# A change to a kernel

A Trainium2 kernel in raw Bass. Each change is traced through the code before it is run; then its result is given, and at the end why.

## The inputs

The reference program's inputs, by name, type and shape:

~~~text
x: float32 [4, 128, 512]
ctx_512: float32 [4, 2048, 256]
L0_xattn_Wq: float32 [512, 512]
L0_xattn_bq: float32 [512]
L0_xattn_Wk: float32 [256, 512]
L0_xattn_bk: float32 [512]
L0_xattn_Wv: float32 [256, 512]
L0_xattn_bv: float32 [512]
L0_attn_D: float32 [512]
L0_attn_Lambda_re: float32 [64]
L0_attn_Lambda_im: float32 [64]
L0_attn_log_dt: float32 [512]
L0_attn_W_re: float32 [512, 64]
L0_attn_W_im: float32 [512, 64]
L0_ffn_w_gate: float32 [512, 8]
L0_ffn_b_gate: float32 [8]
L0_ffn_W1: float32 [8, 512, 2048]
L0_ffn_b1: float32 [8, 2048]
L0_ffn_W2: float32 [8, 2048, 512]
L0_ffn_b2: float32 [8, 512]
~~~

## The kernel

This version passes the check below. Parts that the changes do not touch are left out, as marked.

~~~python
from contextlib import ExitStack
import concourse.bass as bass
from concourse import mybir
F32 = mybir.dt.float32
F32R = mybir.dt.float32r
I32 = mybir.dt.int32
U32 = mybir.dt.uint32
ALU = mybir.AluOpType
ACT = mybir.ActivationFunctionType
AX = mybir.AxisListType.X
P = 128
NB, LQ, D = 4, 128, 512
LK, DC = 2048, 256
NS = 64
NE, DM = 8, 2048
DCH, CCH, MCH = D // P, DC // P, DM // P
# ... lines 17 to 19 left out
AH, BL = 16, 8
HG = P // AH
MAXW = NE + (NB * LQ - NE) // P
HB_CH = 4
NB2 = 2
NSLOT = 8
# ... lines 26 to 32 stand in the diff
ROUND = 1.5 * 2.0 ** 23
TWO_PI = 6.283185307179586
# ... lines 35 to 46 stand in the diff
H_BANK, T_BANK, Y_BANK = (4, 5), (6, 7), 0
FILLS = [(S_BANK[d], ("wqk", d)) for d in range(DCH)]
FILLS += [((T0, T1, T2, O_BANK)[b], ("xnT", b)) for b in range(NB)]
FILLS += [(S_BANK[c], ("q", c)) for c in range(CCH)] + [(O_BANK, ("qb", 0))]
# ... lines 51 to 60 left out
FILLS += [(T1, ("uc", 0)), (T2, ("us", 0)), (T0, ("k2",)), (S_BANK[2], ("uc", 1)), (S_BANK[3], ("us", 1)),
# ... lines 62 to 64 left out
          (T1, ("lg", 2)), (T2, ("x2T", 3)), (T2, ("lg", 3)), (S_BANK[0], ("route",))]
FILLS += [(S_BANK[c], ("xs", c)) for c in range(DCH)]
FILL_NO = {}
FILL_COUNT = [0] * 8
for _bank, _what in FILLS:
    FILL_COUNT[_bank] += 1
    FILL_NO[_what] = (_bank, FILL_COUNT[_bank])
# ... lines 72 to 79 stand in the diff
        def sem(name):
            return stack.enter_context(nc.semaphore(name))
        bank = stack.enter_context(nc.psum_tensor("bank", [P, 8, 512], F32))
        def next_at():
# ... lines 84 to 90 stand in the diff
        hbuf = sb("hbuf", [P, 1024])
        late = sb("late", [P, 5 * D])
        kfreq = late[:, 0:2 * D].rearrange("p (k h) -> p k h", k=2)
        wri = late[:, 2 * D:4 * D].rearrange("p (k h) -> p k h", k=2)
        dt_sb = late[:, 4 * D:5 * D]
        xs_t = late[:].rearrange("p (c n) -> p c n", c=DCH)
        small = sb("small", [P, 1024])
        tab = sb("tab", [P, TABLE_COLS])
        cols = sb("cols", [P, COLS])
        icols = sb("icols", [P, 24], I32)
        def table(name):
            lo, hi = TABLES[name]
            return tab[:, lo:hi]
        ident, ones = table("ident"), table("ones")
# ... lines 105 to 108 left out
        b_tab = ring[:, 7, :].rearrange("p (b h) -> p b h", h=D)
        b_sin1 = ring[:, 6, :].rearrange("p (b h) -> p b h", h=D)
        k_parts = ring[:, 6, :].rearrange("p (b h) -> p b h", h=D)
        b_sin2 = work[:].rearrange("p (b h) -> p b h", h=D)
        xn2 = work[:, 0:2048].rearrange("p (b h) -> p b h", h=D)
        scratch = ring[:, 8:10, :].rearrange("p s n -> p (s n)")
        xn1 = scratch[:, 0:2048].rearrange("p (b h) -> p b h", h=D)
# ... lines 116 to 119 left out
        u_sb = scratch[:, 4096:6144].rearrange("p (b h) -> p b h", h=D)
# ... lines 121 to 124 left out
        def by_heads(v):
            return v.rearrange("p a h -> p (a h)").rearrange("p (g n) -> p g n", n=4 * HG)
        a_mags = [by_heads(v) for v in (u_sb, b_tab[:, 0:4, :], b_tab[:, 4:8, :], b_tab[:, 0:4, :])]
        def heads(v):
            return v.rearrange("p (g h) -> p g h", h=HG)
        def steps_of(first, last):
            return slice(HG * first, HG * last)
        wk_at = 4 * D - DCH * (DC + 1)
        wk_sb = late[:, wk_at:4 * D].rearrange("p (e c) -> p e c", e=DCH)
        spectra = [[half[:, i * D:(i + 1) * D] for i in range(4)] for half in (work[:, 2048:4096], probs)]
        bv_sb = scratch[0:1, 7168 + 2 * DC:8192]
        xn2_t = wri[:, 1, :].rearrange("p (c n) -> p c n", c=DCH)
# ... lines 137 to 149 stand in the diff
        x_lo = nc.alloc_sbuf_tensor_at("x_lo", [P, DCH, P], F32R, offset=work_at + 3584 * 4)
        h_hi = nc.alloc_sbuf_tensor_at("h_hi", [P, 2, HB_CH, P], F32R, offset=hbuf_at)
        h_lo = nc.alloc_sbuf_tensor_at("h_lo", [P, 2, HB_CH, P], F32R, offset=work_at + 1024 * 4)
        xn2_hi = [w_hi[:, 2 + b // 2, b % 2, :] for b in range(NB)]
        xn2_lo = [w_lo[:, 2 + b // 2, b % 2, :] for b in range(NB)]
        onehot = nc.alloc_sbuf_tensor_at("onehot", [P, NB, D], F32R, offset=work_at)
        _next = [0]
        def col(n):
            _next[0] += n
            assert _next[0] <= COLS
# ... lines 160 to 166 stand in the diff
        bkq_prod, bkq_sum = col(DCH), col(1)
        qbias, wqb, q_bk = col(3), col(DCH), col(NB)
        row_stats, nbias = col(2 * NB * NQ), col(NB)
        qmax, rsum = row_stats[:, 0:NB * NQ], row_stats[:, NB * NQ:]
        rmax, rmax_q, rtot = col(1), col(1), col(1)
        quarter = col(1)
        spare = row_stats
        logits = tab[:, TABLES["pick"][0]:TABLES["pick"][0] + NB * NE].rearrange("p (b e) -> p b e", e=NE)
        rt0 = TABLES["cos_f"][0]
        def route(i, n):
            return tab[:, rt0 + i:rt0 + i + n]
        lmax = route(0, 4)
        lsub = route(4, 32).rearrange("p (b e) -> p b e", e=NE)
        first = route(36, 32).rearrange("p (b e) -> p b e", e=NE)
# ... lines 181 to 187 stand in the diff
        cum9 = tab[:, rt1 + 40:rt1 + 49]
        slot_e = tab[:, rt1 + 57:rt1 + 89].rearrange("p (b e) -> p b e", e=NE)
        slot = tab[:, rt1 + 89:rt1 + 93]
        rt2 = TABLES["cos_t"][0]
# ... lines 192 to 198 left out
        row_i = icols[:, 17:21].bitcast(U32)
        wg_sb = sb("wg_sb", [P, DCH, NE])
        bg_sb = sb("bg_sb", [P, NE])
        d_sb = kfreq[0:1, 1, :]
        filled = [sem(f"bank{k}_filled") for k in range(8)]
        drained = [sem(f"bank{k}_drained") for k in range(8)]
        place_loaded = [sem(f"place{k}_loaded") for k in range(NSLOT)]
        params_loaded, tab_loaded, x_loaded = sem("params_loaded"), sem("tab_loaded"), sem("x_loaded")
        bkq_loaded = sem("bkq_loaded")
        qk_loaded, bv_loaded, wri_loaded = sem("qk_loaded"), sem("bv_loaded"), sem("wri_loaded")
        wv_loaded, gate_loaded, d_loaded = sem("wv_loaded"), sem("gate_loaded"), sem("d_loaded")
        bias_loaded = sem("bias_loaded")
        b2_loaded = [sem(f"b2_{i}_loaded") for i in range(NB2)]
        dve_step = sem("dve_step")
        dt_ready, step_mag_ready, step_ph_ready = sem("dt_ready"), sem("step_mag_ready"), sem("step_ph_ready")
        half_ready, zeros_ready = sem("half_ready"), sem("zeros_ready")
        a_mags_ready, b_mags_ready, a_mags_used = sem("a_mags_ready"), sem("b_mags_ready"), sem("a_mags_used")
        coarse_start = sem("coarse_start")
        a_phase_ready, b_phase_ready = sem("a_phase_ready"), sem("b_phase_ready")
        b_turned_ready = sem("b_turned_ready")
        turns_ready = sem("turns_ready")
        a_sin_ready, b_sin_ready = sem("a_sin_ready"), sem("b_sin_ready")
        b_tab_ready = sem("b_tab_ready")
        var_ready, rstd_ready = sem("var_ready"), sem("rstd_ready")
        xn1_ready, bkq_ready, rmax_ready = sem("xn1_ready"), sem("bkq_ready"), sem("rmax_ready")
        u_ready, xn2_ready = sem("u_ready"), sem("xn2_ready")
        xn2_hi_ready, xn2_lo_ready = sem("xn2_hi_ready"), sem("xn2_lo_ready")
        hot_ready, lsub_ready, lexp_ready = sem("hot_ready"), sem("lsub_ready"), sem("lexp_ready")
        windows_ready, rows_ready = sem("windows_ready"), sem("rows_ready")
        onehot_ready, pad_ready = sem("onehot_ready"), sem("pad_ready")
        x_hi_ready, xw_ready = sem("x_hi_ready"), sem("xw_ready")
        parts_used = sem("parts_used")
        hi_ready, lo_ready = sem("hi_ready"), sem("lo_ready")
        h_copied = [sem(f"h{p}_copied") for p in range(2)]
        t_filled = [sem(f"t{p}_filled") for p in range(2)]
        h_relu = [sem(f"h{p}_relu") for p in range(2)]
# ... lines 235 to 242 stand in the diff
            return j // NSLOT + (3 if weight_place(j) < NB else 1)
        def after_fill(eng, what):
            b, n = FILL_NO[what]
            eng.wait_ge(filled[b], n)
        def after_read(eng, what):
            b, n = FILL_NO[what]
            eng.wait_ge(drained[b], n)
        def may_fill(eng, what):
            b, n = FILL_NO[what]
            if n > 1:
                eng.wait_ge(drained[b], n - 1)
            return bank[:, b, :]
        def did_fill(ins, what):
            ins.then_inc(filled[FILL_NO[what][0]], 1)
        def may_read(eng, what):
            after_fill(eng, what)
            return bank[:, FILL_NO[what][0], :]
        def did_read(ins, what):
            ins.then_inc(drained[FILL_NO[what][0]], 1)
        def sorted_tokens(eng, c, copy):
            src = may_read(eng, ("xs", c))
# ... lines 264 to 267 left out
        def unit_of(e, n):
            what, i = BLOCKS[n // 2]
            return UNITS * e + (0 if what == "h" else 2) + i // 2
        def weight_part(e, n):
            what, i = BLOCKS[n // 2]
# ... lines 273 to 279 left out
        def wait_block(eng, w, what, i):
            back = i < 0
            n = 2 * BLOCKS.index((what, i % 4)) + 2
            eng.wait_ge(parts_used, PARTS * w + n + (0 if back else PARTS))
        def halved(n):
# ... lines 285 to 292 stand in the diff
        @block.sync
        def _(sp):
# ... lines 295 to 301 stand in the diff
                    .then_inc(place_loaded[2 * (b % 2)], 16)
            def load_context(b):
                sp.dma_start(ring[:, 2 * (b % 2) + 1, :], ctx[b].rearrange("(p k) c -> p (k c)", p=P)) \
                    .then_inc(place_loaded[2 * (b % 2) + 1], 16)
            load_turned(0)
            load_context(0)
            sp.dma_start(wv_sb, wv.rearrange("(c p) n -> p c n", p=P)).then_inc(wv_loaded, 16)
            load_turned(1)
            load_context(1)
            after_fill(sp, ("wqk", DCH - 1))
            sp.dma_start(wri, w_ri.rearrange("k n h -> n k h")).then_inc(wri_loaded, 16)
            sp.dma_start(d_sb, d_skip).then_inc(d_loaded, 16)
            after_fill(sp, ("q", CCH - 1))
            sp.dma_start(bv_sb, bv.rearrange("(o d) -> o d", o=1)).then_inc(bv_loaded, 16)
            after_fill(sp, ("s", 0, NQ - 1))
            load_turned(2)
            after_fill(sp, ("s", 1, NQ - 1))
            load_turned(3)
            after_fill(sp, ("pv", 0))
            load_context(2)
            after_fill(sp, ("pv", 1))
            load_context(3)
            def load_unit(j):
# ... lines 325 to 332 left out
                sp.dma_start(dst, src).then_inc(place_loaded[weight_place(j)], 16)
            for j in range(NSLOT):
                after_fill(sp, (("s", 2, NQ - 1), ("s", 3, NQ - 1), ("pv", 2), ("pv", 3), ("k1", K1 - 1), ("k1", K1 - 1),
                                ("k1", K1 - 1), ("k2",))[j])
                load_unit(j)
            sp.wait_ge(windows_ready, 1)
            last = [sp.value_load(win_i[0:1, e + 1:e + 2], min_val=0, max_val=MAXW) for e in range(NE)]
            def load_b2(e):
                sp.dma_start(b2_sb[e % NB2], b2[e].partition_broadcast(P)).then_inc(b2_loaded[e % NB2], 16)
            def next_b2(e):
                sp.wait_ge(y_added, last[e] + 1)
                sp.wait_ge(b2_loaded[e % NB2], 16 * (e // NB2 + 1))
                load_b2(e + NB2)
            after_fill(sp, ("xs", DCH - 1))
            for e in range(NB2):
                load_b2(e)
            for j in range(NSLOT, NE * UNITS):
                e, u = divmod(j - NSLOT, UNITS)
                if u == 0 and e > 0:
                    next_b2(e - 1)
                block = BLOCKS.index(("h" if u < 2 else "o", 2 * (u % 2) + 1))
                sp.wait_ge(parts_used, PARTS * last[e] + 2 * block + 2)
                sp.wait_ge(place_loaded[weight_place(j)], 16 * (weight_count(j) - 1))
# ... lines 356 to 365 stand in the diff
            act.dma_start(times_c, times).then_inc(params_loaded, 16)
            act.dma_start(bkq_sb, bkq.rearrange("(e p) k -> p e k", p=P)).then_inc(bkq_loaded, 16)
            act.dma_start(wg_sb[:], w_gate.rearrange("(c p) e -> p c e", p=P)).then_inc(gate_loaded, 16)
            act.dma_start(bg_sb[:], b_gate.partition_broadcast(P)).then_inc(gate_loaded, 16)
# ... lines 370 to 374 left out
            def turns(first, last):
                for i in range(first, last):
                    if i < AH:
                        dst, shift = a_tab[:, :, steps_of(i, i + 1)], phase_c[:, 0:1]
                    else:
                        dst, shift = heads(b_sin1[:, i - AH, :]), phase_c[:, 1:2]
                    ins = act.activation(dst, heads(dt_sb), ACT.Identity, scale=step_ph[:, i:i + 1], bias=shift)
                    if i % 2:
                        ins.then_inc(turns_ready, 1)
            def a_sines(i):
                act.wait_ge(a_phase_ready, 2 * i + 2)
                sines = a_tab[:, :, steps_of(max(4 * i, 1), 4 * i + 4)]
                act.activation(sines, sines, ACT.Sin, scale=-TWO_PI).then_inc(a_sin_ready, 1)
            def b_sines(i):
                act.wait_ge(b_turned_ready, 2 * i + 2)
                sines = b_sin1[:, max(4 * i, 1):4 * i + 4, :]
                act.activation(sines, sines, ACT.Sin, scale=-TWO_PI).then_inc(b_sin_ready, 1)
                act.wait_ge(half_ready, 2)
                sines = b_sin2[:, max(4 * i, 1):4 * i + 4, :]
                act.activation(sines, sines, ACT.Sin, scale=-TWO_PI, bias=quarter).then_inc(b_sin_ready, 1)
            def weights_copy(d):
                src = may_read(act, ("wqk", d))
                act.activation(wqk[:, d, :], src[:, 0:DC], ACT.Identity)
                if d == DCH - 1:
                    act.activation(qbias, src[:, DC + 4:DC + 7], ACT.Identity)
                did_read(act.activation(wqb[:, d:d + 1], src[:, DC:DC + 1], ACT.Identity), ("wqk", d))
            def turned_rows(b):
                src = may_read(act, ("xnT", b))
                did_read(act.activation(xn1_t[:, :, b * P:(b + 1) * P], src.rearrange("p (c n) -> p c n", c=DCH),
                                        ACT.Identity), ("xnT", b))
            turns(1, AH)
# ... lines 406 to 412 left out
            did_read(act.activation(q_t[:, 0, :], src, ACT.Identity, bias=qbias[:, 0:1]), ("q", 0))
            turns(AH + 1, AH + BL // 2)
            a_sines(1)
            a_sines(2)
            turns(AH + BL // 2, AH + BL)
# ... lines 418 to 427 left out
            def turned_gate_rows(b):
# ... lines 429 to 431 left out
                did_read(act.activation(xn2_t, src.rearrange("p (c n) -> p c n", c=DCH), ACT.Identity), ("x2T", b))
            def a_magnitudes(first, last):
                act.wait_ge(step_mag_ready, 1)
                for step in range(first, last):
# ... lines 436 to 439 left out
                    ins = act.activation(a_mags[i][:, :, steps_of(k, k + 1)], heads(dt_sb), ACT.Exp,
                                         scale=step_mag[:, step:step + 1])
                    if step % 4 == 3:
                        ins.then_inc(a_mags_ready, 1)
            def b_magnitudes(first, last):
                act.wait_ge(a_mags_used, 3 if first >= 4 else 4)
                for k in range(first, last):
                    if k == 0:
                        act.wait_ge(wri_loaded, 16)
                        act.activation(b_tab[0:NS, 0, :], wri[0:NS, 0, :], ACT.Identity)
                        ins = act.activation(b_tab[NS:P, 0, :], wri[NS:P, 1, :], ACT.Identity, scale=-1.0)
                    else:
                        ins = act.activation(b_tab[:, k, :], dt_sb, ACT.Exp, scale=step_mag[:, AH + k:AH + k + 1])
                    if k % 4 == 3:
                        ins.then_inc(b_mags_ready, 1)
            def turned_probs(b, j):
# ... lines 456 to 458 left out
                did_read(act.activation(probs_t[:, KPQ * j:KPQ * j + KPQ, :],
                                        src.rearrange("p (k n) -> p k n", k=KPQ), ACT.Identity),
# ... lines 461 to 506 left out
            did_read(act.activation(kfreq[:, 1, :], src, ACT.Identity), ("k3", 1))
            def rows_high(b):
                act.wait_ge(xn2_ready, b + 1)
                act.activation(xn2_hi[b], xn2[:, b, :], ACT.Identity).then_inc(xn2_hi_ready, 1)
# ... lines 511 to 519 left out
            for c in range(0, DCH, 2):
                sorted_tokens(act, c, lambda dst, src: act.activation(dst, src, ACT.Identity))
            def split_high(e, w, n):
                unit = unit_of(e, n)
                act.wait_ge(place_loaded[weight_place(unit)], 16 * weight_count(unit))
                act.wait_ge(parts_used, PARTS * (w + 1) + n - NSPLIT + 1)
                if n == 2:
                    after_fill(act, ("xs", DCH - 1))
                act.activation(w_hi[:, n % NSPLIT, :, :], weight_part(e, n), ACT.Identity).then_inc(hi_ready, 1)
# ... lines 529 to 535 stand in the diff
            def block_relu(e, w, k):
                block_may_relu(act, 0, w, k)
                for i in range(HB_CH):
                    m = 2 * HB_CH * k + i
                    ins = act.activation(hid[0][:, i * P:(i + 1) * P], bank[:, T_BANK[0], i * P:(i + 1) * P], ACT.Relu,
                                         bias=b1_sb[:, e, m:m + 1])
                ins.then_inc(h_relu[0], 1)
# ... lines 543 to 549 stand in the diff
            act.wait_ge(rows_sent, 32)
            for e in range(NE):
                with act.If(bounds[e] < bounds[e + 1]):
                    with act.Fori(bounds[e], bounds[e + 1]) as w:
                        for n in range(4):
                            split_high(e, w, n)
                        outputs_copy(w)
                        for n in range(4, 6):
                            split_high(e, w, n)
                        block_copy(w, 0)
                        for n in (7,):
                            split_high(e, w, n)
                        block_relu(e, w, 0)
                        block_high(w, 0)
                        for n in range(8, 10):
                            split_high(e, w, n)
                        block_high(w, 1)
# ... lines 567 to 577 stand in the diff
            steps = [0]
            def link(ins):
                steps[0] += 1
                ins.then_inc(dve_step, 1)
                dve.wait_ge(dve_step, steps[0])
            dve.memset(m_half, -0.5).then_inc(half_ready, 1)
            dve.memset(quarter, TWO_PI / 4).then_inc(half_ready, 1)
            dve.wait_ge(dt_ready, 2)
            dve.tensor_scalar(step_mag, step_l, decay, -1.0, ALU.mult, ALU.mult).then_inc(step_mag_ready, 1)
            dve.tensor_scalar(step_ph, step_l, lam_c[:, 1:2], 1.0 / TWO_PI, ALU.mult, ALU.mult) \
                .then_inc(step_ph_ready, 1)
            def phases(turns, whole, n, ready):
                dve.wait_ge(turns_ready, n)
                if n > 1:
                    dve.wait_ge(*((a_phase_ready, n - 1) if n <= AH // 2 + 1 else (b_phase_ready, n - AH // 2 - 1)))
                link(dve.tensor_scalar(whole, turns, ROUND, ROUND, ALU.add, ALU.subtract))
# ... lines 594 to 597 left out
            def b_phases(i):
                first, last = max(2 * i, 1), 2 * i + 2
                phases(b_sin1[:, first:last, :], round_v[:, 0:last - first, :], AH // 2 + i + 1, b_phase_ready)
            def b_turned(i):
                dve.wait_ge(b_phase_ready, i + 1)
                dve.wait_ge(rows_sent, 32)
                here = b_sin1[:, max(2 * i, 1):2 * i + 2, :]
                dve.scalar_tensor_tensor(out=b_sin2[:, max(2 * i, 1):2 * i + 2, :], in0=here, scalar=-0.25, in1=here,
                                         op0=ALU.is_lt, op1=ALU.add).then_inc(b_turned_ready, 1)
            norms = [0]
            def norm_stats(tiles):
                first = max(norms[0] - 1, 0) % NB
                norms[0] += 1
                for i, t in enumerate(tiles, first):
                    link(dve.bn_stats(bn6, x_sb[:, t, :]))
                    link(dve.bn_aggr(mv[:, 2 * i:2 * i + 2], bn6))
                var = mv.rearrange("p (t k) -> p t k", k=2)[:, first:first + len(tiles), 1:2]
                dve.tensor_scalar(var_eps[:, first:first + len(tiles)].unsqueeze(2), var, EPS, None, ALU.add) \
                    .then_inc(var_ready, 1)
                return norms[0], first
            def normalized(which, tiles, dst, ready):
                number, first = which
                dve.wait_ge(rstd_ready, number)
                for i, t in enumerate(tiles):
                    k = first + i
                    ins = dve.tensor_scalar(dst[i], x_sb[:, t, :], mv[:, 2 * k:2 * k + 1], rstd[:, k:k + 1],
                                            ALU.subtract, ALU.mult)
# ... lines 625 to 627 left out
            dve.wait_ge(x_loaded, 16)
            which = norm_stats(range(NB))
            dve.wait_ge(bkq_loaded, 16)
            link(dve.tensor_tensor(bkq_prod, bkq_sb[:, :, 0], bkq_sb[:, :, 1], ALU.mult))
            dve.tensor_reduce(bkq_sum, bkq_prod, AX, ALU.add).then_inc(bkq_ready, 1)
# ... lines 633 to 643 left out
            did_read(dve.tensor_scalar(q_t[:, 1, :], src, qbias[:, 1:2], None, ALU.add), ("q", 1))
# ... lines 645 to 648 left out
            did_read(dve.tensor_scalar(q_bk[:, 0:1], src[:, 0:1], qbias[:, 2:3], None, ALU.add), ("qb", 0))
# ... lines 650 to 652 left out
            def row_bias(b):
                link(dve.tensor_reduce(rmax, qmax[:, NQ * b:NQ * b + NQ], AX, ALU.max))
                link(dve.tensor_tensor(rmax_q, rmax, q_bk[:, b:b + 1], ALU.add))
                dve.tensor_tensor(nbias[:, b:b + 1], q_bk[:, b:b + 1], rmax_q, ALU.subtract).then_inc(rmax_ready, 1)
            def a_table(i):
# ... lines 658 to 660 left out
                rows = a_tab[:, :, steps_of(4 * i + first, 4 * i + 4)]
                dve.tensor_tensor(rows, rows, a_mags[i][:, :, steps_of(first, 4)], ALU.mult).then_inc(a_mags_used, 1)
            def fine(i):
                return slice(max(4 * i, 1), 4 * i + 4)
            def b_weighted(i, k):
# ... lines 666 to 668 left out
                return dve.tensor_tensor(sines, sines, wri[:, k, :].unsqueeze(1).to_broadcast([P, sines.shape[1], D]),
                                         ALU.mult)
            def b_sum(i):
                rows = fine(i)
                return dve.tensor_tensor(b_sin1[:, rows, :], b_sin1[:, rows, :], b_sin2[:, rows, :], ALU.add)
            def b_table(i):
                rows = fine(i)
                dve.wait_ge(b_mags_ready, 2 - i)
                dve.tensor_tensor(b_tab[:, rows, :], b_tab[:, rows, :], b_sin1[:, rows, :], ALU.mult) \
                    .then_inc(b_tab_ready, 1)
            def kernel_part(f):
                own = table("own").unsqueeze(1).unsqueeze(1).to_broadcast([P, 4, BL, HG])
                src = may_read(dve, ("k1", f)).rearrange("p (g b two h) -> p g b two h", g=4, b=BL, two=2)
# ... lines 682 to 684 left out
                dst = k_parts.rearrange("p b (g two h) -> p g b two h", two=2, h=HG)[:, g:g + 4, :, two, :]
                did_read(dve.tensor_tensor(dst, src[:, :, :, two, :], own, ALU.mult), ("k1", f))
# ... lines 687 to 692 left out
            def attention_out(b):
                src = may_read(dve, ("pv", b))
                link(dve.tensor_reduce(rtot, rsum[:, NQ * b:NQ * b + NQ], AX, ALU.add))
                link(dve.reciprocal(rtot, rtot))
# ... lines 697 to 747 left out
            link(ins)
# ... lines 749 to 761 left out
            link(ins)
# ... lines 763 to 767 left out
            link(b_weighted(0, 1))
# ... lines 769 to 776 left out
            link(ins)
# ... lines 778 to 780 left out
            link(b_weighted(1, 1))
            attention_out(2)
            link(b_sum(1))
# ... lines 784 to 812 left out
            def rows_low(b):
                dve.wait_ge(xn2_hi_ready, b + 1)
                dve.wait_ge(xn2_ready, b + 1)
                dve.tensor_tensor(xn2_lo[b], xn2[:, b, :], xn2_hi[b], ALU.subtract).then_inc(xn2_lo_ready, 1)
# ... lines 817 to 829 left out
            link(dve.tensor_reduce(lmax, logits, AX, ALU.max))
            link(dve.tensor_tensor(first, logits, per_e(lmax), ALU.is_equal))
            link(dve.tensor_tensor(first, first, table("rank_e").unsqueeze(1).to_broadcast([P, NB, NE]), ALU.mult))
            link(dve.tensor_reduce(fmax, first, AX, ALU.max))
            dve.tensor_tensor(hot, first, per_e(fmax), ALU.is_equal).then_inc(hot_ready, 1)
            dve.tensor_tensor(lsub, logits, per_e(lmax), ALU.subtract).then_inc(lsub_ready, 1)
            link(dve.memset(seq_before[:, 0, :], 0.0))
            src = may_read(dve, ("route",))
            ranks = src[:, 0:NB * NE].rearrange("p (b e) -> p b e", e=NE)
            seq_counts = src[:, NB * NE:2 * NB * NE].rearrange("p (b e) -> p b e", e=NE)
            for b in range(NB):
                link(dve.tensor_tensor(seq_before[:, b + 1, :], seq_before[:, b, :], seq_counts[:, b, :], ALU.add))
            counts = seq_before[:, NB, :]
            did_read(dve.tensor_tensor(slot_e, seq_before[:, 0:NB, :], ranks, ALU.add), ("route",))
            before = table("before_e").rearrange("p (e f) -> p e f", f=NE)
            link(dve.tensor_tensor(cum_prod, before, counts.unsqueeze(1).to_broadcast([P, NE + 1, NE]), ALU.mult))
            link(dve.tensor_reduce(off9, cum_prod, AX, ALU.add))
            dve.tensor_scalar(nwin, counts, P / 2 - 0.5, 1.0 / P, ALU.add, ALU.mult)
            after_read(dve, ("route",))
            link(dve.tensor_tensor(slot_e, slot_e, off9[:, 0:NE].unsqueeze(1).to_broadcast([P, NB, NE]), ALU.add))
            link(dve.tensor_tensor(slot_e, slot_e, hot, ALU.mult))
            link(dve.tensor_reduce(slot, slot_e, AX, ALU.add))
            link(dve.tensor_tensor(slot_k, slot.unsqueeze(2).to_broadcast([P, NB, NB]),
                                   table("blocks").unsqueeze(1).to_broadcast([P, NB, NB]), ALU.subtract))
            for b in range(NB):
                dve.tensor_tensor(onehot[:, b, :].rearrange("p (k s) -> p k s", k=NB),
                                  table("iota").unsqueeze(1).to_broadcast([P, NB, P]),
                                  slot_k[:, b, :].unsqueeze(2).to_broadcast([P, NB, P]), ALU.is_equal) \
                    .then_inc(onehot_ready, 1)
            link(dve.tensor_scalar(nwin, nwin, ROUND, None, ALU.add))
            link(dve.tensor_scalar(nwin, nwin, ROUND, None, ALU.subtract))
            link(dve.tensor_tensor(cum_prod, before, nwin.unsqueeze(1).to_broadcast([P, NE + 1, NE]), ALU.mult))
            link(dve.tensor_reduce(cum9, cum_prod, AX, ALU.add))
# ... lines 863 to 874 stand in the diff
            bounds.append(dve.value_load(win_i[0:1, 1:2], min_val=0, max_val=MAXW))
            offset = dve.value_load(off_i[0:1, 0:1], min_val=0, max_val=NB * P)
            for c in range(1, DCH, 2):
                sorted_tokens(dve, c, dve.tensor_copy)
# ... lines 879 to 882 left out
            def block_copy(w, k):
                block_may_copy(dve, 1, w, k)
                dve.tensor_copy(hid[1], bank[:, H_BANK[1], :]).then_inc(h_copied[1], 1)
            def block_relu(e, w, k):
                block_may_relu(dve, 1, w, k)
                for i in range(HB_CH):
                    m = HB_CH * (2 * k + 1) + i
                    ins = dve.tensor_scalar(hid[1][:, i * P:(i + 1) * P], bank[:, T_BANK[1], i * P:(i + 1) * P],
                                            b1_sb[:, e, m:m + 1], 0.0, ALU.add, ALU.max)
# ... lines 892 to 904 stand in the diff
                    offset = dve.value_load(off_i[0:1, e:e + 1], min_val=0, max_val=NB * P)
                with dve.If(bounds[e] < bounds[e + 1]):
                    with dve.Fori(bounds[e], bounds[e + 1]) as w:
                        x_win = xs_t[:, :, bass.ds(window_row(offset, w - bounds[e]), P)]
# ... lines 909 to 911 left out
                        for n in (0, 1, 2, 3, 4, 5, 7):
                            low_part(e, w, n)
                        block_copy(w, 0)
                        block_low(w, 0)
                        block_relu(e, w, 0)
                        for n in range(8, 10):
                            low_part(e, w, n)
                        block_low(w, 1)
# ... lines 920 to 933 stand in the diff
                tiles = slice(0, NB) if k == 1 else slice((k - 2) % NB, (k - 2) % NB + 1)
# ... lines 935 to 945 stand in the diff
            pool.wait_ge(half_ready, 1)
            for k in range(2 * NB + 1):
                inverse_root(k + 1)
# ... lines 949 to 970 stand in the diff
                return slice(c * P, (c + 1) * P)
            pe.wait_ge(qk_loaded, 32)
            for d in range(DCH):
# ... lines 974 to 1026 left out
            def probs_context(b, quarters=range(NQ)):
                for j in quarters:
# ... lines 1029 to 1031 left out
                    dst = bank[:, O_BANK, 0:DC]
# ... lines 1033 to 1037 left out
            def kernel_products(f):
                dst = may_fill(pe, ("k1", f))
                for i in range(4):
                    wide = 4 * (f % (K1 // 2)) + i
                    ins = pe.matmul(dst[:, i * P:(i + 1) * P], a_tab[:, 2 * wide + f // (K1 // 2), :],
                                    b_tab[:, :, 2 * HG * wide:2 * HG * (wide + 1)], start=True, stop=True)
                did_fill(ins, ("k1", f))
            def kernel_in_time():
# ... lines 1046 to 1050 left out
                pick = table("pick")
                for i in range(BL):
                    ins = pe.matmul(dst, pick[:, BL - 1 - i:BL - 1 - i + P], k_parts[:, i, :],
                                    start=False, stop=i == BL - 1)
                did_fill(ins, ("k2",))
            def kernel_in_frequency():
                after_read(pe, ("k2",))
                for i in range(2):
                    dst = may_fill(pe, ("k3", i))
                    did_fill(pe.matmul(dst, table(("cos_f", "sin_f")[i]), k_time, start=True, stop=True), ("k3", i))
# ... lines 1061 to 1075 left out
            def to_frequency(b):
                pe.wait_ge(u_ready, b + 1)
                for what, name in ((("uc", b), "cos_f"), (("us", b), "sin_f")):
                    dst = may_fill(pe, what)
                    did_fill(pe.matmul(dst, table(name), u_sb[:, b, :], start=True, stop=True), what)
            def to_time(b):
# ... lines 1082 to 1085 left out
                pe.matmul(dst, table("cos_t"), cos1, start=True, stop=False)
                pe.matmul(dst, table("cos_t"), cos2, start=False, stop=False)
                pe.matmul(dst, table("sin_t"), sin1, start=False, stop=False)
                did_fill(pe.matmul(dst, table("sin_t"), sin2, start=False, stop=True), ("y", b))
            def turn_gate_rows(b):
                pe.wait_ge(xn2_ready, b + 1)
                dst = may_fill(pe, ("x2T", b))
                for c in range(DCH):
                    ins = pe.transpose(dst[:, col_slice(c)], xn2[:, b, col_slice(c)], ident)
# ... lines 1095 to 1151 left out
            dst = may_fill(pe, ("route",))
            pe.wait_ge(hot_ready, 1)
            pe.matmul(dst[:, 0:NB * NE], table("earlier"), hot_2d, start=True, stop=True)
            ins = pe.matmul(dst[:, NB * NE:2 * NB * NE], ones, hot_2d, start=True, stop=True)
            did_fill(ins, ("route",))
# ... lines 1157 to 1164 left out
            def products(e, w, what, i, dst, rows, start, stop):
                for g in range(2):
                    n = 2 * BLOCKS.index((what, i)) + g
                    if n in WHOLE:
# ... lines 1169 to 1171 left out
                    else:
                        pe.wait_ge(lo_ready, HALVED * w + halved(n))
                        terms = [(rows(x, 2 * g + c), part[:, n % NSPLIT, c, :])
# ... lines 1175 to 1179 left out
            def hidden(e, w, i):
                p, k = i % 2, i // 2
                pe.wait_ge(h_copied[p], 2 * w + k + 1)
                products(e, w, "h", i, bank[:, H_BANK[p], :], lambda x, d: (x_hi, x_lo)[x][:, d, :], True, True)
            def turn_hidden(w, i):
                p, k = i % 2, i // 2
                pe.wait_ge(h_copied[p], 2 * w + k + 2)
                pe.wait_ge(h_relu[p], 2 * w + k + 1)
                for c in range(HB_CH):
                    ins = pe.transpose(bank[:, T_BANK[p], col_slice(c)], hid[p][:, col_slice(c)], ident)
# ... lines 1190 to 1196 stand in the diff
            for b in range(8):
                pe.wait_ge(drained[b], FILL_COUNT[b])
            for e in range(NE):
                with pe.If(bounds[e] < bounds[e + 1]):
                    with pe.Fori(bounds[e], bounds[e + 1]) as w:
# ... lines 1202 to 1207 left out
                        pe.wait_ge(y_copied, w + 1)
# ... lines 1209 to 1215 left out
def shape_tables():
    import numpy as np
    t = np.zeros((P, TABLE_COLS), np.float32)
    def put(name, value):
        lo, hi = TABLES[name]
        t[:, lo:hi] = value
    p = np.arange(P)
    angle = np.pi * (((2 * p[None, :] + 1) * p[:, None]) % (4 * P)) / (2 * P)
    put("ident", np.eye(P))
    put("ones", 1.0)
    put("cos_f", np.cos(angle))
    put("sin_f", np.sin(angle))
    put("cos_t", np.cos(angle.T) / P)
    put("sin_t", np.sin(angle.T) / P)
    put("pick", np.arange(P + BL - 1)[None, :] == (BL * (p // HG) + BL - 1)[:, None])
    put("own", np.arange(HG)[None, :] == (p % HG)[:, None])
# ... lines 1232 to 1237 stand in the diff
def time_tables():
    import numpy as np
    p = np.arange(P)
    times = np.tile(np.concatenate([BL * np.arange(AH), np.arange(BL)]), (P, 1))
    turns = np.where(p[:, None] < NS, [[0.25, 0.25, 0.5]], [[0.0, 0.5, 0.75]])
    return np.concatenate([times, turns], 1).astype(np.float32)
def kernel(**inputs):
    import numpy as np
    import concourse.bacc as bacc
    from concourse.bass_utils import run_bass_kernel_spmd
    g = {k: np.asarray(v) for k, v in inputs.items()}
    nc = bacc.Bacc("TRN2", target_bir_lowering=False, num_devices=1)
    w_re_t, w_im_t = g["L0_attn_W_re"].T, g["L0_attn_W_im"].T
    lam = np.stack([g["L0_attn_Lambda_re"], g["L0_attn_Lambda_im"]], 1)
    arrays = {
        "x": g["x"].reshape(NB * LQ, D),
# ... lines 1254 to 1256 left out
        "wkb_t": np.concatenate([g["L0_xattn_Wk"].T, g["L0_xattn_bk"][:, None]], 1),
        "bkq": np.stack([g["L0_xattn_bk"], g["L0_xattn_bq"]], 1),
# ... lines 1259 to 1261 left out
        "w_ri": np.stack([np.concatenate([w_re_t, w_re_t]), np.concatenate([w_im_t, w_im_t])]),
        "lam": np.concatenate([lam, lam]),
        "d_skip": g["L0_attn_D"].reshape(1, D),
# ... lines 1265 to 1273 left out
    arrays = {f"in_{k}": np.ascontiguousarray(v) for k, v in arrays.items()}
    args = [nc.dram_tensor(k, v.shape, mybir.dt.from_np(v.dtype), kind="ExternalInput").ap()
            for k, v in arrays.items()]
    out = nc.dram_tensor("out", (NB * LQ, D), F32, kind="ExternalOutput").ap()
    perceiver_layer(nc, *args, out)
    r = run_bass_kernel_spmd(nc, [arrays], core_ids=[0])
    return r.results[0]["out"].reshape(NB, LQ, D)
~~~

## The check

Each version is built for the chip and then run in the instruction-level simulator with its race detector on. The run must end, and the outputs must be finite and agree with the reference within bounds. A version can fail by a data race, a semaphore race, a deadlock, NaN or inf, wrong values, a read of memory that it has not written, or a refusal by the build. The simulator fills memory that was never written with NaN and refuses most reads of bytes that still belong to an earlier tile.

## Change 1, to the kernel above

~~~diff
--- before.py
+++ after.py
@@ -26,7 +26,7 @@
 NSPLIT = 4
 BLOCKS = (("h", 0), ("h", 1), ("h", 2), ("o", 0), ("h", 3), ("o", 1), ("o", 2), ("o", 3))
 PARTS = 2 * len(BLOCKS)
-WHOLE = (6, 12, 13, 15)
+WHOLE = (6, 14, 15)
 HALVED = PARTS - len(WHOLE)
 UNITS = 4
 EPS = 1e-5
@@ -35,12 +35,12 @@
 TABLES = {}
 _at = 0
 for _name, _n in (("ident", P), ("ones", P), ("cos_f", P), ("sin_f", P), ("cos_t", P), ("sin_t", P),
-                  ("pick", P + BL - 1), ("own", HG), ("earlier", P), ("iota", P), ("blocks", NB), ("rank_e", NE),
+                  ("pick", P + BL - 1), ("own", HG), ("token", NB), ("earlier", P), ("iota", P), ("blocks", NB), ("rank_e", NE),
                   ("before_e", (NE + 1) * NE)):
     TABLES[_name] = (_at, _at + _n)
     _at += _n
 TABLE_COLS = _at
-COLS = 172
+COLS = 148
 K1 = 16
 S_BANK = [0, 1, 2, 3]
 T0, T1, T2, O_BANK = 4, 5, 6, 7
@@ -72,8 +72,7 @@
 def perceiver_layer(nc, x, ctx, ctx_turned, wq_t, wkb_t, bkq, wv, bv, log_dt, w_ri, lam, d_skip,
                     w_gate, b_gate, w1, b1, w2, b2, times, tables, out):
     x_rows = x.rearrange("(b t) h -> t b h", t=P)
-    out_rows = out.rearrange("(b t) h -> t b h", t=P)
-    y_rows = nc.dram_tensor("y_rows", ((NB + 1) * P, D), F32, kind="Internal").ap()
+    sorted_rows = nc.dram_tensor("sorted_rows", ((NB + 1) * P, D + 2), F32, kind="Internal").ap()
     with ExitStack() as stack:
         def sb(name, shape, dt=F32):
             return stack.enter_context(nc.sbuf_tensor(name, shape, dt))
@@ -84,7 +83,9 @@
             return -(-nc.sbuf_base // 32) * 32
         ring_at = next_at()
         ring = sb("ring", [P, NSLOT + 2, 4096])
-        x_sb = sb("x_sb", [P, NB, D])
+        x_ext = sb("x_ext", [P, NB, D + 2])
+        x_sb = x_ext[:, :, 0:D]
+        x_rows_w = x_ext[:, 0, :]
         work_at = next_at()
         work = sb("work", [P, 4096])
         hbuf_at = next_at()
@@ -137,13 +138,12 @@
         wv_sb = hbuf[:].rearrange("p (c n) -> p c n", c=CCH)
         round_v = small[:].rearrange("p (a h) -> p a h", h=D)
         by_group = small[:].rearrange("p (g n) -> p g n", n=2 * HG)
-        zeros = work[:, 0:D]
+        pad_rows = work[:, 0:D + 2]
         k_time = small[:, 0:D]
         b1_sb = small[:, 0:NE * MCH].rearrange("p (e c) -> p e c", e=NE)
         y_out = small[:, 512:1024]
         b2_sb = [work[:, i * D:(i + 1) * D] for i in range(NB2)]
         hid = [work[:, 2048 + i * D:2560 + i * D] for i in range(2)]
-        y_tok = xn2
         w_hi = nc.alloc_sbuf_tensor_at("w_hi", [P, NSPLIT, 2, 512], F32R, offset=ring_at + NSLOT * 16384)
         w_lo = nc.alloc_sbuf_tensor_at("w_lo", [P, NSPLIT, 2, 512], F32R, offset=ring_at + (NSLOT + 1) * 16384)
         x_hi = nc.alloc_sbuf_tensor_at("x_hi", [P, DCH, P], F32R, offset=work_at + 3072 * 4)
@@ -160,7 +160,7 @@
             return cols[:, _next[0] - n:_next[0]]
         lam_c, decay, times_c = col(2), col(1), col(AH + BL + 3)
         step_l, phase_c = times_c[:, 0:AH + BL], times_c[:, AH + BL:]
-        step_mag, step_ph = col(AH + BL), col(AH + BL)
+        step_mag, step_ph = col(AH + BL), step_l
         bn6, mv = col(6), col(2 * NB)
         rstd, var_eps, m_half = col(NB), col(NB), col(NB)
         bkq_sb = col(2 * DCH).rearrange("p (e k) -> p e k", k=2)
@@ -181,7 +181,9 @@
         hot_2d = route(68, 32)
         hot = hot_2d.rearrange("p (b e) -> p b e", e=NE)
         fmax = route(100, 4)
-        psum_e, prob = route(104, 4), route(108, 4)
+        psum_e = route(104, 4)
+        prob = x_ext[:, :, D:D + 1].rearrange("p b o -> p (b o)")
+        token = x_ext[:, :, D + 1:D + 2].rearrange("p b o -> p (b o)").bitcast(U32)
         rt1 = TABLES["sin_f"][0]
         lexp = tab[:, rt1:rt1 + 32].rearrange("p (b e) -> p b e", e=NE)
         nwin = tab[:, rt1 + 32:rt1 + 40]
@@ -235,8 +237,8 @@
         h_hi_ready = [sem(f"h{p}_hi_ready") for p in range(2)]
         h_lo_ready = [sem(f"h{p}_lo_ready") for p in range(2)]
         y_copied, y_added, rows_sent = sem("y_copied"), sem("y_added"), sem("rows_sent")
-        gathered = [sem(f"gathered{b}") for b in range(NB)]
-        result_ready, result_sent = sem("result_ready"), sem("result_sent")
+        sorted_sent, prob_ready = sem("sorted_sent"), sem("prob_ready")
+        x_rows_loaded, x_rows_ready = sem("x_rows_loaded"), sem("x_rows_ready")
         def weight_place(j):
             return (0, 2, 1, 3, 4, 5, 7, 6)[j % NSLOT]
         def weight_count(j):
@@ -285,8 +287,11 @@
             return n + 1 - len([m for m in WHOLE if m <= n])
         def block_may_copy(eng, p, w, k):
             wait_block(eng, w, "h", 2 * k + p)
-            eng.wait_ge(h_lo_ready[p], 2 * w + k + 1)
-            wait_block(eng, w, "o", 2 * k + p - 2)
+            if p == 0 or k == 1:
+                eng.wait_ge(h_lo_ready[p], 2 * w + k + 1 if p == 0 else w + 2)
+            before = 2 * k + p - 2
+            if not {2 * BLOCKS.index(("o", before % 4)) + g for g in range(2)}.isdisjoint(WHOLE):
+                wait_block(eng, w, "o", before)
         def block_may_relu(eng, p, w, k):
             eng.wait_ge(t_filled[p], 2 * w + k + 2)
         block = stack.enter_context(nc.Block())
@@ -295,7 +300,7 @@
             sp.dma_start(dt_sb, log_dt.partition_broadcast(P)).then_inc(params_loaded, 16)
             sp.dma_start(wk_sb, wkb_t.rearrange("(e p) c -> p e c", p=P)).then_inc(qk_loaded, 16)
             sp.dma_start(wq_sb, wq_t.rearrange("(e p) d -> p e d", p=P)).then_inc(qk_loaded, 16)
-            sp.dma_start(x_sb[:], x_rows).then_inc(x_loaded, 16)
+            sp.dma_start(x_sb, x_rows).then_inc(x_loaded, 16)
             sp.dma_start(tab[:], tables).then_inc(tab_loaded, 16)
             def load_turned(b):
                 sp.dma_start(ctx_t[b], ctx_turned[b].rearrange("(c p) n -> p c n", p=P)) \
@@ -356,10 +361,6 @@
                 load_unit(j)
             for e in range((NE * UNITS - NSLOT) // UNITS - 1, NE - NB2):
                 next_b2(e)
-            for b in range(NB):
-                sp.wait_ge(result_ready, b + 1)
-                sp.dma_start(out_rows[:, b, :], x_sb[:, b, :]).then_inc(result_sent, 16)
-            sp.wait_ge(result_sent, 16 * NB)
         @block.scalar
         def _(act):
             act.dma_start(lam_c, lam).then_inc(params_loaded, 16)
@@ -529,7 +530,8 @@
             def outputs_copy(w):
                 act.wait_ge(parts_used, PARTS * w + PARTS)
                 act.wait_ge(rows_sent, 16 * w + 16)
-                act.activation(y_out, bank[:, Y_BANK, :], ACT.Identity).then_inc(y_copied, 1)
+                act.wait_ge(sorted_sent, 16 * NB)
+                act.activation(y_out, bank[:, Y_BANK, :], ACT.Identity, scale=x_rows_w[:, D:D + 1]).then_inc(y_copied, 1)
             def block_copy(w, k):
                 block_may_copy(act, 0, w, k)
                 act.activation(hid[0], bank[:, H_BANK[0], :], ACT.Identity).then_inc(h_copied[0], 1)
@@ -543,7 +545,7 @@
             def block_high(w, i):
                 p, k = i % 2, i // 2
                 act.wait_ge(h_relu[p], 2 * w + k + 2)
-                wait_block(act, w, "o", i - 2)
+                wait_block(act, w, "o", i - 2 if p == 0 else i - 4)
                 act.activation(h_hi[:, p, :, :], hid[p].rearrange("p (m s) -> p m s", m=HB_CH), ACT.Identity) \
                     .then_inc(h_hi_ready[p], 1)
             act.wait_ge(bias_loaded, 16)
@@ -567,11 +569,10 @@
                         for n in range(10, 12):
                             split_high(e, w, n)
                         block_copy(w, 1)
+                        for n in range(12, 14):
+                            split_high(e, w, n)
                         block_relu(e, w, 1)
                         block_high(w, 2)
-                        for n in (14,):
-                            split_high(e, w, n)
-                        block_high(w, 3)
             outputs_copy(bounds[NE])
         @block.vector
         def _(dve):
@@ -863,12 +864,13 @@
             dve.tensor_copy(win_i, cum9).then_inc(windows_ready, 1)
             dve.tensor_copy(off_i, off9[:, 0:NE]).then_inc(windows_ready, 1)
             dve.tensor_copy(row_i, slot).then_inc(rows_ready, 1)
+            dve.tensor_copy(token, table("token")).then_inc(rows_ready, 1)
             one_ahead = [*h_copied, *t_filled, *h_relu, *h_lo_ready, y_added]
             for i, s in enumerate(one_ahead + PARTS * [parts_used]):
                 dve.memset(spare[:, i:i + 1], 0.0).then_inc(s, 1)
             dve.wait_ge(lexp_ready, 1)
             link(dve.tensor_reduce(psum_e, lexp, AX, ALU.add))
-            link(dve.reciprocal(prob, psum_e))
+            dve.reciprocal(prob, psum_e).then_inc(prob_ready, 1)
             dve.memset(xs_t[:, :, NB * P:], 0.0).then_inc(pad_ready, 1)
             dve.wait_ge(windows_ready, 2)
             bounds = [dve.value_load(win_i[0:1, 0:1], min_val=0, max_val=MAXW)]
@@ -892,13 +894,18 @@
                 ins.then_inc(h_relu[1], 1)
             def block_low(w, i):
                 p, k = i % 2, i // 2
-                dve.wait_ge(h_hi_ready[p], 2 * w + k + 1)
+                dve.wait_ge(h_hi_ready[p], 2 * w + k + 1 if p == 0 else w + 1)
                 dve.tensor_tensor(h_lo[:, p, :, :], hid[p].rearrange("p (m s) -> p m s", m=HB_CH), h_hi[:, p, :, :],
                                   ALU.subtract).then_inc(h_lo_ready[p], 1)
             def low_part(e, w, n):
                 dve.wait_ge(hi_ready, HALVED * w + halved(n))
                 dve.tensor_tensor(w_lo[:, n % NSPLIT, :, :], weight_part(e, n), w_hi[:, n % NSPLIT, :, :],
                                   ALU.subtract).then_inc(lo_ready, 1)
+            def bias_added(e, w):
+                dve.wait_ge(x_rows_loaded, 16 * w + 16)
+                dve.wait_ge(b2_loaded[e % NB2], 16 * (e // NB2 + 1))
+                dve.scalar_tensor_tensor(out=x_rows_w[:, 0:D], in0=b2_sb[e % NB2], scalar=x_rows_w[:, D:D + 1],
+                                         in1=x_rows_w[:, 0:D], op0=ALU.mult, op1=ALU.add).then_inc(x_rows_ready, 1)
             for e in range(NE):
                 if e > 0:
                     bounds.append(dve.value_load(win_i[0:1, e + 1:e + 2], min_val=0, max_val=MAXW))
@@ -920,14 +927,11 @@
                         for n in range(10, 12):
                             low_part(e, w, n)
                         block_copy(w, 1)
+                        for n in range(12, 14):
+                            low_part(e, w, n)
                         block_low(w, 2)
                         block_relu(e, w, 1)
-                        low_part(e, w, 14)
-                        block_low(w, 3)
-            for b in range(NB):
-                dve.wait_ge(gathered[b], 16)
-                dve.scalar_tensor_tensor(out=x_sb[:, b, :], in0=y_tok[:, b, :], scalar=prob[:, b:b + 1],
-                                         in1=x_sb[:, b, :], op0=ALU.mult, op1=ALU.add).then_inc(result_ready, 1)
+                        bias_added(e, w)
         @block.gpsimd
         def _(pool):
             def inverse_root(k):
@@ -935,11 +939,12 @@
                 pool.wait_ge(var_ready, k)
                 pool.tensor_tensor(rstd[:, tiles], var_eps[:, tiles], m_half[:, tiles], ALU.pow) \
                     .then_inc(rstd_ready, 1)
-            pool.memset(zeros, 0.0).then_inc(zeros_ready, 1)
-            pool.wait_ge(zeros_ready, 1)
+            pool.memset(pad_rows[:, 0:D + 1], 0.0).then_inc(zeros_ready, 1)
+            pool.memset(pad_rows[:, D + 1:D + 2], 1.0).then_inc(zeros_ready, 1)
+            pool.wait_ge(zeros_ready, 2)
             for i in range(2):
                 rows = slice(i * P // 2, (i + 1) * P // 2)
-                pool.dma_start(y_rows[NB * P:, :][rows], zeros[rows]).then_inc(rows_sent, 16)
+                pool.dma_start(sorted_rows[NB * P:, :][rows], pad_rows[rows]).then_inc(rows_sent, 16)
             pool.memset(a_tab[0:NS, :, steps_of(0, 1)], 1.0).then_inc(coarse_start, 1)
             pool.memset(a_tab[NS:P, :, steps_of(0, 1)], 0.0).then_inc(coarse_start, 1)
             pool.wait_ge(coarse_start, 2)
@@ -949,22 +954,28 @@
             pool.wait_ge(windows_ready, 2)
             bounds = [pool.value_load(win_i[0:1, e:e + 1], min_val=0, max_val=MAXW) for e in range(NE + 1)]
             offsets = [pool.value_load(off_i[0:1, e:e + 1], min_val=0, max_val=NB * P) for e in range(NE)]
+            pool.wait_ge(rows_ready, 2)
+            pool.wait_ge(prob_ready, 1)
+            for b in range(NB):
+                pool.indirect_dma_start(sorted_rows, bass.IndirectOffsetOnAxis(ap=row_i[:, b:b + 1], axis=0),
+                                        x_ext[:, b, :], None).then_inc(sorted_sent, 16)
+            pool.wait_ge(sorted_sent, 16 * NB)
             for e in range(NE):
-                pool.wait_ge(b2_loaded[e % NB2], 16 * (e // NB2 + 1))
                 with pool.If(bounds[e] < bounds[e + 1]):
                     with pool.Fori(bounds[e], bounds[e + 1]) as w:
                         first_row = window_row(offsets[e], w - bounds[e])
+                        pool.wait_ge(y_copied, w + 1)
+                        pool.wait_ge(rows_sent, 16 * w + 32)
+                        pool.dma_start(x_rows_w, sorted_rows[bass.ds(first_row, P), :]).then_inc(x_rows_loaded, 16)
+                        pool.wait_ge(x_rows_ready, w + 1)
                         pool.wait_ge(y_copied, w + 2)
-                        pool.tensor_tensor(y_out, y_out, b2_sb[e % NB2], ALU.add).then_inc(y_added, 1)
+                        pool.tensor_tensor(y_out, y_out, x_rows_w[:, 0:D], ALU.add).then_inc(y_added, 1)
                         pool.wait_ge(y_added, w + 2)
-                        pool.dma_start(y_rows[bass.ds(first_row, P), :], y_out).then_inc(rows_sent, 16)
+                        pool.tensor_tensor(rstd, m_half, m_half, ALU.mult)
+                        pool.indirect_dma_start(out, bass.IndirectOffsetOnAxis(ap=x_rows_w[:, D + 1:D + 2].bitcast(U32), axis=0),
+                                                y_out, None, bounds_check=NB * LQ - 1, oob_is_err=False) \
+                            .then_inc(rows_sent, 16)
             pool.wait_ge(rows_sent, 16 * bounds[NE] + 32)
-            pool.tensor_tensor(rstd, m_half, m_half, ALU.mult)
-            pool.wait_ge(rows_ready, 1)
-            for b in range(NB):
-                pool.indirect_dma_start(y_tok[:, b, :], None, y_rows,
-                                        bass.IndirectOffsetOnAxis(ap=row_i[:, b:b + 1], axis=0)) \
-                    .then_inc(gathered[b], 16)
         @block.tensor
         def _(pe):
             def col_slice(c):
@@ -1190,7 +1201,10 @@
                 ins.then_inc(t_filled[p], 1)
             def output(e, w, i):
                 p, k = i % 2, i // 2
-                pe.wait_ge(h_lo_ready[p], 2 * w + k + 2)
+                if i == 3:
+                    pe.wait_ge(h_relu[p], 2 * w + k + 2)
+                else:
+                    pe.wait_ge(h_lo_ready[p], 2 * w + k + 2 if p == 0 else w + 2)
                 products(e, w, "o", i, bank[:, Y_BANK, :], lambda x, c: (h_hi, h_lo)[x][:, p, c, :], i == 0, i == 3)
             pe.wait_ge(windows_ready, 2)
             bounds = [pe.value_load(win_i[0:1, e:e + 1], min_val=0, max_val=MAXW) for e in range(NE + 1)]
@@ -1232,6 +1246,7 @@
     put("earlier", p[:, None] < p[None, :])
     put("iota", np.arange(P))
     put("blocks", P * np.arange(NB))
+    put("token", P * np.arange(NB)[None, :] + p[:, None])
     put("rank_e", NE - np.arange(NE))
     put("before_e", (np.arange(NE)[None, :] < np.arange(NE + 1)[:, None]).ravel())
     return t
~~~

### Trace

1. The diff, in order:
 - `WHOLE` becomes (6, 14, 15), so `HALVED` = 13.
 - Table `token` is added and `COLS` becomes 148.
 - `y_rows` becomes `sorted_rows` with 514 columns.
 - `x_sb` becomes a view of `x_ext`, and `x_rows_w` is `x_ext[:, 0, :]`.
 - `zeros` becomes `pad_rows`, and `y_tok` goes.
 - `step_ph` aliases `step_l`; `prob` and `token` move into `x_ext` columns 512 and 513.
 - New semaphores are `sorted_sent`, `prob_ready`, `x_rows_loaded`, `x_rows_ready`.
 - `block_may_copy`, `block_high`, `block_low` and `output` get new counts.
 - SP loses the result stores.
 - ACT's `outputs_copy` gains a scale operand.
 - DVE gains `bias_added`.
 - Pool scatters the tokens first, then per window loads rows, adds and scatters to `out`.

2. Columns. `step_ph` gave up `col(AH + BL)` = 24, and 172 - 24 = 148, so the assert holds. DVE reads `step_l` for `step_mag` and then multiplies it in place for `step_ph`. The read comes earlier on the same engine, and the in-place operation has identical input and output. `phase_c` starts after the 24 columns and is untouched.

3. Split counts. ACT's splits are n = 0..3, 4, 5, 7, 8, 9, 10, 11, 12, 13, which is 13. DVE's `low_part` list is the same 13 in the same order. For n = 12, w = 0 ACT waits for `parts_used` ≥ 16 + 12 - 4 + 1 = 25, meaning parts 0..8 are used, and slot 0 last held part 8. For n = 0 of w = 1 it waits for 32 - 3 = 29, so part 12 is used. The slots are protected.

4. `h_hi[1]` and `h_lo[1]` are now filled once a window. `block_high(w, 1)` calls `wait_block(..., "o", -3)`, which is `("o", 1)` of the previous window: n = 12, `parts_used` ≥ 16w + 12. `block_low(w, 1)` waits for `h_hi_ready[1]` ≥ w + 1. `h_lo_ready[1]` starts at 1, so it reaches w + 2, which is what `output(.., 1)` asks. Block o3 is whole and waits for `h_relu[1]` ≥ 2w + 3; that is 1 initially plus two per window, so DVE's second relu satisfies it. The operand lines of the whole branch are left out.

5. Does `block_may_copy` drop a needed wait on `hid`? For p = 0, k = 0, `before` is -2, o2 = {12, 13}, not whole; `h_lo_ready[0]` ≥ 2w + 1 covers the last low part. For p = 0, k = 1, o0 = {6, 7} meets `WHOLE`, so it waits. For p = 1, k = 0, o3 of the previous window is waited for. For p = 1, k = 1, o1 is split and `h_lo_ready[1]` ≥ w + 2 is asked. Every reader implied by these lines is ordered.

6. Can the moved splits deadlock? ACT's splits 12 and 13 need parts 8 and 9, which belong to h3. DVE's `block_copy(w, 1)` waits for h3 anyway. Neither of the parts needs relu of block 2. The printed lines show no cycle.

7. `pad_rows` takes `work` columns 0..513. `b_sin2` row 1 starts at 512, but `b_turned` waits `rows_sent` ≥ 32, so both pad stores have landed. The two memsets make `zeros_ready` 2, the value waited for. The pad token is 1.0, bits 0x3F800000, above the bounds check of 511, so it is skipped.

8. Token scatter. `rows_ready` = 2 covers `row_i` and `token`; `prob_ready` covers column 512; the x columns were last written by DVE's earlier adds, which these later DVE increments cover too. All four scatters share `sorted_sent`, but only the full 64 is waited for. Every byte of `x_ext` sent has a writer. A window reads rows up to 512 + 128 = 640, the size of `sorted_rows`.

9. Pool window w waits `y_copied` ≥ w + 1 and `rows_sent` ≥ 16w + 32, then issues the DMA into `x_rows_w` with `.then_inc(x_rows_loaded, 16)`. The write comes after ACT's old scale read and after the scatter that used the old tokens. Write-after-read is ordered here.

10. The reader of the new rows on ACT: `act.activation(y_out, bank[:, Y_BANK, :], ACT.Identity, scale=x_rows_w[:, D:D + 1])`. In `outputs_copy(w)` this handles window w - 1 and needs that window's DMA. Its waits are `parts_used` ≥ 16w + 16, `rows_sent` ≥ 16w + 16, `sorted_sent` ≥ 64. Does any of them imply `x_rows_loaded` ≥ 16w?
 For w = 1: `sorted_sent` is older than the load. `rows_sent` ≥ 32 is met by the two pad stores alone. `parts_used` ≥ 32 says that PE finished window 0.

11. Does PE's finish imply it? PE's o3 waits for `h_relu[1]`, raised in DVE's `block_relu(e, w, 1)`. The only wait on `x_rows_loaded` is in `bias_added(e, w)`, which stands after that relu on DVE. So PE's last parts of window 0 do not depend on it. ACT's other waits of window 0 on DVE and PE (`h_relu[1]`, `t_filled`, `h_lo_ready`) are also raised before `bias_added(0)`. `x_rows_ready` is waited for only by Pool.

12. For a middle window, w = 3: `rows_sent` ≥ 64 means the scatters of windows 0 and 1 are done, so their loads too. The load for window 2 is issued by Pool after that same count 64 and `y_copied` ≥ 3. Its completion is again unseen by ACT. SP's `next_b2` waits on `y_added`, but only gates weights two experts later, so it orders older windows and not window w - 1. The last call `outputs_copy(bounds[NE])` has the same hole. The Trainium skill's DMA page states that data has landed only when the full completion increment has been waited for; ACT has no such wait, directly or through another engine.

13. Remaining places. `bias_added` writes columns 0..511 while ACT reads 512, so they do not overlap. Pool's add waits for `x_rows_ready` ≥ w + 1 and `y_copied` ≥ w + 2. The scatter to `out` waits for `y_added` ≥ w + 2, and overlapping windows are serialised by `rows_sent`. These close.

14. The DMA write of `x_rows_w[:, D]` and ACT's read of it as scale lack any ordering chain, already for the first window. On usual timing the load is long finished and the values would be right, so wrong values should not come first; the race detector should name this pair. The build and the semaphore counts show nothing earlier. The forecast is a data race.

Verdict before the run: it fails with a data race (chance of passing: 12 in 100).

### Result

The version failed with a data race.

~~~text
RaceCondition: Single-core race (core 0)
READ(x_ext) without proper synchronization with prior op WRITE(x_ext) that updates x_rows_loaded to 16, but this READ only waited on x_rows_loaded >= 0. The prior op is SDMA packets on SWDGE queue 0 (qPoolDynamic) engines 0,1,2,3,4,5,6,7,8,9,10,11,12,13,14,15 (#6 on engine 0).
Prior Instruction I-3565 :  PL DMACopy out=[dt.float32@x_ext_set:[[2056, 128], [1, 514]], R64[Pool_bcreg0_lo:Pool_bcreg0_hi]] in=[dt.float32@sorted_rows_set:R[Pool_tmp_3563][[514, 128], [1, 514]], R64[Pool_bcreg0_lo:Pool_bcreg0_hi]] queue=qPoolDynamic mode=Copy oob_is_err=True cce_op=AluOpType.bypass single_packet=False ant_dge_precooked=False  update:S[x_rows_loaded]+=16
Current Instruction I-686 : ACT Activation wait:S[sorted_sent]>=64 out=[dt.float32@small_set+512:[[1024, 128], [1, 512]]] in=[dt.float32@bank_set:[[4096, 128], [1, 512]], 0, dt.float32@x_ext_set+512:[[2056, 128], [1, 1]], 0] func=ActivationFunctionType.Identity  update:S[y_copied]++1
~~~

## Why change 1 failed

Another version passed the same check. Against the failing version:

~~~diff
--- before.py
+++ after.py
@@ -531,6 +531,7 @@
                 act.wait_ge(parts_used, PARTS * w + PARTS)
                 act.wait_ge(rows_sent, 16 * w + 16)
                 act.wait_ge(sorted_sent, 16 * NB)
+                act.wait_ge(x_rows_ready, w + 1)
                 act.activation(y_out, bank[:, Y_BANK, :], ACT.Identity, scale=x_rows_w[:, D:D + 1]).then_inc(y_copied, 1)
             def block_copy(w, k):
                 block_may_copy(act, 0, w, k)
@@ -865,7 +866,7 @@
             dve.tensor_copy(off_i, off9[:, 0:NE]).then_inc(windows_ready, 1)
             dve.tensor_copy(row_i, slot).then_inc(rows_ready, 1)
             dve.tensor_copy(token, table("token")).then_inc(rows_ready, 1)
-            one_ahead = [*h_copied, *t_filled, *h_relu, *h_lo_ready, y_added]
+            one_ahead = [*h_copied, *t_filled, *h_relu, *h_lo_ready, y_added, x_rows_ready]
             for i, s in enumerate(one_ahead + PARTS * [parts_used]):
                 dve.memset(spare[:, i:i + 1], 0.0).then_inc(s, 1)
             dve.wait_ge(lexp_ready, 1)
@@ -967,7 +968,7 @@
                         pool.wait_ge(y_copied, w + 1)
                         pool.wait_ge(rows_sent, 16 * w + 32)
                         pool.dma_start(x_rows_w, sorted_rows[bass.ds(first_row, P), :]).then_inc(x_rows_loaded, 16)
-                        pool.wait_ge(x_rows_ready, w + 1)
+                        pool.wait_ge(x_rows_ready, w + 2)
                         pool.wait_ge(y_copied, w + 2)
                         pool.tensor_tensor(y_out, y_out, x_rows_w[:, 0:D], ALU.add).then_inc(y_added, 1)
                         pool.wait_ge(y_added, w + 2)
~~~

The pair is named by the message. Pool's `pool.dma_start(x_rows_w, sorted_rows[bass.ds(first_row, P), :])` (I-3565) raises `x_rows_loaded` to 16. ACT's `scale=x_rows_w[:, D:D + 1]` (I-686) reads column 512 of the same rows, having waited on that semaphore only for 0.

`outputs_copy(w)` scales window w - 1, so `outputs_copy(1)` needs window 0's load. Its waits are `parts_used` ≥ 32 (PE done with window 0), `rows_sent` ≥ 32 (the two pad stores alone) and `sorted_sent` ≥ 64 (the token scatters, before the load). The one wait on `x_rows_loaded` is in `bias_added`, which DVE runs after the relu that PE's last block needs, and ACT never waited on its result.

The repair adds `act.wait_ge(x_rows_ready, w + 1)`. `bias_added` raises that semaphore after its load wait. Putting it in `one_ahead` starts it at 1, so `outputs_copy(0)` passes and `outputs_copy(1)` needs 2, that is `bias_added(0)`. Pool's count moves to w + 2 to match. This orders the read by a true completion and cures the race.

The deciding rule, a DMA's data has landed only once its full increment is waited for, is in the Trainium skill's DMA page. A chip could therefore scale a window by an old probability; not run.

The trace in hindsight. The forecast was right. Steps 10 and 11 decided it: at w = 1 the three waits are 32, 32 and 64, and none follows the load.

Step 12 is false in "only gates weights two experts later". `load_b2(e + NB2)` loads the bias two experts later, while `next_b2(e - 1)` stands before the weight units of expert e + 2, three after e - 1. The hole remains, as in two windows of one expert.

Step 14's "On usual timing the load is long finished" is a guess. The result settles the missing order, not the timing. Step 4 leaves the whole-branch operands to lines left out.

To carry over. When an operand of an existing instruction is moved into a buffer that a DMA refills inside the loop, follow each of that engine's waits, with counts, to the DMA's full completion; a wait on the same load by another engine protects only readers that wait on something raised after it.
